# A change to a kernel

A Trainium2 kernel in Tile for eight cores. Each change is traced through the code before it is run; then its result is given, and at the end why.

## The inputs

From the reference program:

~~~python
kernel_name = 'mk_macaron_d1_jaxref_r8_df00b2'
~~~

The reference program's inputs, by name, type and shape, before any split over the cores:

~~~text
L0_attn_x: bfloat16 [4, 512, 128]
L0_attn_Wq: bfloat16 [128, 128]
L0_attn_Wk: bfloat16 [128, 128]
L0_attn_Wv: bfloat16 [128, 128]
L0_ffn_ln1_g: bfloat16 [128]
L0_ffn_ln1_b: bfloat16 [128]
L0_ffn_ln2_g: bfloat16 [128]
L0_ffn_ln2_b: bfloat16 [128]
L0_ffn_wq: bfloat16 [128, 128]
L0_ffn_bq: bfloat16 [128]
L0_ffn_wk: bfloat16 [128, 128]
L0_ffn_bk: bfloat16 [128]
L0_ffn_wv: bfloat16 [128, 128]
L0_ffn_bv: bfloat16 [128]
L0_ffn_wo: bfloat16 [128, 128]
L0_ffn_bo: bfloat16 [128]
L0_ffn_gate_w: bfloat16 [128, 8]
L0_ffn_gate_b: bfloat16 [8]
L0_ffn_w1: bfloat16 [8, 128, 512]
L0_ffn_b1: bfloat16 [8, 512]
L0_ffn_w2: bfloat16 [8, 512, 128]
L0_ffn_b2: bfloat16 [8, 128]
~~~

## The kernel

This version passes the check below.

~~~python
import math
import concourse.bass as bass
from concourse import mybir
from concourse.libnrt import (
    TRN2_NUM_CORES_PER_NODE as NODE,
    PhysicalAddress,
    get_dma_mask_from_physical,
    logical_to_physical_core_id,
)
from concourse.kernels.custom_comms.operand import DstId, remote_transfer
F32 = mybir.dt.float32
F16 = mybir.dt.float16
BF = mybir.dt.bfloat16
I32 = mybir.dt.int32
U32 = mybir.dt.uint32
A = mybir.ActivationFunctionType
O = mybir.AluOpType
X = mybir.AxisListType.X
EPS = 1e-5
SH = 0.25
NEG = -30000.0
C1 = 35.0
RMAX, RMIN = 1e30, 1e-30
TINY = 1e-37
W2 = 8
ISQ8 = 1.0 / math.sqrt(8.0)
ISQ128 = 1.0 / math.sqrt(128.0)
NE = 8
E = mybir.EngineType
def input_shard_spec():
    return {}
def _arms(tc, engines):
    for arm in tc.SwitchCoreId(engines, n=2 * NODE):
        yield arm, arm.logical % 8
def _send(cc, arm, rank, sem, src, dst, n_eng):
    base = arm.logical - arm.logical % 8
    pd = logical_to_physical_core_id(base + rank, arm.node_id_4, trn_type="TRN2")
    m = get_dma_mask_from_physical(arm.pa.phys, pd)
    es = [e for e in range(16) if m >> e & 1][:n_eng]
    assert len(es) == n_eng
    pa = PhysicalAddress.from_phys(pd)
    cc.remote_dma_fused(
        [
            remote_transfer(
                dst_ids=[DstId(rid=pa.rid, pnc=pa.pnc)],
                dma_engine_mask=sum(1 << e for e in es),
                remote_sem=sem.sem,
                src=src,
                dst=dst,
            )
        ]
    )
QC = [0, 2]
PH = [[0, 1], [2, 3]]
class Kern:
    def __init__(self, tc, ins, out, cp, wp, ps_s, ps_m, ps_v):
        self.tc, self.nc, self.ins, self.out = tc, tc.nc, ins, out
        self.cp, self.wp, self.ps_s, self.ps_m, self.ps_v = cp, wp, ps_s, ps_m, ps_v
    def mps(self, shape, dt=F32):
        return self.ps_m.tile(shape, dt, tag="m", name="m")[:]
    def load(self):
        nc, tc, cp, ins = self.nc, self.tc, self.cp, self.ins
        p = lambda n: ins["L0_ffn_" + n]
        w = {n: cp.tile([128, 128], BF, name=n) for n in ("wk", "wq", "wv", "wo", "Wq", "Wk", "Wv")}
        self.w = w
        self.vb = cp.tile([128, 8], BF, name="vb")
        self.gw = cp.tile([128, 8], BF, name="gw")
        self.row = cp.tile([1, 128 + 8], BF, name="row")
        o = 0
        self.b1b = [cp.tile([128, 2048], BF, name=f"b1b{i}") for i in range(2)]
        self.b2n = cp.tile([8, 128], BF, name="b2n")
        self.bor, o = cp.tile([128, 128], BF, name="bor"), o + 128
        self.gbr = self.row[:, o : o + 8]
        self.w1 = [cp.tile([128, 4, 512], BF, name=f"w1{i}") for i in range(2)]
        self.w2 = cp.tile([128, 8, 4, 128], BF, name="w2")
        one = lambda ap: ap.rearrange("(o n) -> o n", o=1)
        col = lambda eng, i, n: eng.dma_start(out=self.vb[:, i : i + 1], in_=p(n)[:].rearrange("(p o) -> p o", o=1))
        xd = ins["L0_attn_x"]
        S, G = nc.sync, nc.gpsimd
        col(G, 2, "ln2_g")
        col(G, 3, "ln2_b")
        for arm, r in _arms(tc, [mybir.EngineType.SP]):
            h = r & 1
            for i, b in enumerate((h, 1 - h, 2 + h, 3 - h)):
                S.dma_start(out=self.xb[i][:], in_=xd[r // 2, b * 128 : b * 128 + 128, :])
                if i == 0:
                    col(S, 0, "ln1_g")
                    col(S, 1, "ln1_b")
                    col(S, 4, "bq")
                    S.dma_start(out=w["wk"][:], in_=p("wk")[:, :])
                    S.dma_start(out=w["wq"][:], in_=p("wq")[:, :])
        S.dma_start(out=w["wv"][:], in_=p("wv")[:, :])
        for i in range(2):
            S.dma_start(out=self.w1[i][:], in_=p("w1")[4 * i : 4 * i + 4, :, :].rearrange("e h f -> h e f"))
            S.dma_start(out=self.b1b[i][:], in_=one(p("b1")[4 * i : 4 * i + 4, :].flatten()).to_broadcast([128, 2048]))
        S.dma_start(out=w["wo"][:], in_=p("wo")[:, :])
        col(S, 5, "bv")
        S.dma_start(out=self.bor[:], in_=one(p("bo")[:]).to_broadcast([128, 128]))
        S.dma_start(out=self.gw[:], in_=p("gate_w")[:, :])
        S.dma_start(out=self.gbr, in_=one(p("gate_b")[:]))
        S.dma_start(out=self.w2[:], in_=p("w2")[:, :, :].rearrange("e (p c) h -> p e c h", c=4))
        S.dma_start(out=self.b2n[:], in_=p("b2")[:, :])
        for n in ("Wq", "Wk", "Wv"):
            S.dma_start(out=w[n][:], in_=ins["L0_attn_" + n][:, :])
    def consts(self):
        nc, tc, cp = self.nc, self.tc, self.cp
        G, V = nc.gpsimd, nc.vector
        nc.scalar.preload_act_table_set("natural_log_exp_and_others")
        mk = cp.tile([128, 4, 4], F16, name="mk")
        G.memset(mk[:], 1.0)
        G.affine_select(out=mk[:], in_=mk[:], compare_op=O.is_ge, fill=0.0, base=0, pattern=[[-8, 4], [-32, 4]], channel_multiplier=1)
        G.affine_select(out=mk[:], in_=mk[:], compare_op=O.is_ge, fill=0.0, base=7, pattern=[[8, 4], [32, 4]], channel_multiplier=-1)
        self.ident = cp.tile([128, 128], F16, name="ident")
        G.memset(self.ident[:], 1.0)
        G.affine_select(out=self.ident[:], in_=self.ident[:], compare_op=O.is_equal, fill=0.0, base=0, pattern=[[-1, 128]], channel_multiplier=1)
        self.warm = cp.tile([128, 512], F16, name="warm")
        V.memset(self.warm[:], 0.0)
        self.eps = cp.tile([128, 2], F32, name="epst")
        V.memset(self.eps[:, 0:1], EPS)
        V.memset(self.eps[:, 1:2], EPS * EPS)
        self.mc1 = cp.tile([128, 1], F32, name="mc1")
        V.memset(self.mc1[:], -C1)
        self.mh2 = cp.tile([128, 4], F32, name="mh2")
        V.memset(self.mh2[:], -0.5)
        self.one1 = cp.tile([1, 128], F16, name="one1")
        V.memset(self.one1[:], 1.0)
        self.onesh = cp.tile([1, 128], F16, name="onesh")
        V.memset(self.onesh[:], 1.0 / (128.0 * SH))
        self.R = cp.tile([128, 68], F32, name="R")
        V.memset(self.R[:], 1.0)
        self.vaugp = [[cp.tile([128, 2, 8, 2, 9], F16, name=f"vaug{f}{c}") for c in range(2)] for f in range(2)]
        self.vaug = [[self.vaugp[f][c // 2][:, c % 2] for c in range(4)] for f in range(2)]
        self.vaug2p = [cp.tile([128, 2, 129], F16, name=f"vaug2{c}") for c in range(2)]
        self.vaug2 = [self.vaug2p[c // 2][:, c % 2] for c in range(4)]
        for c in range(4):
            V.memset(self.vaug[0][c], 1.0)
        self.vec = cp.tile([128, 6], F32, name="vec")
        self.g1, self.b1, self.g2, self.b2, self.bq, self.bv = (self.vec[:, i : i + 1] for i in range(6))
        self.M = cp.tile([128, 16, 128], F16, name="M")
        self.mk = mk
    def masks(self, gs):
        for g in gs:
            self.nc.vector.tensor_copy(self.M[:, 4 * g : 4 * g + 4, :], self.mk[:, :, g].unsqueeze(2).to_broadcast([128, 4, 128]))
    def consts1(self):
        G = self.nc.gpsimd
        self.nc.vector.tensor_copy(self.vec[:, 0:2], self.vb[:, 0:2])
        G.tensor_copy(self.vec[:, 4:5], self.vb[:, 4:5])
    def consts2(self):
        nc, tc, cp = self.nc, self.tc, self.cp
        G, V = nc.gpsimd, nc.vector
        G.tensor_copy(self.vec[:, 2:4], self.vb[:, 2:4])
        self.identb = cp.tile([128, 128], BF, name="identb")
        G.tensor_copy(self.identb[:], self.ident[:])
        self.iot = cp.tile([128, 8], F32, name="iot")
        G.iota(self.iot[:], pattern=[[1, 8]], base=0, channel_multiplier=0, allow_small_or_imprecise_dtypes=True)
        self.mask0 = cp.tile([128, 2, 2, 128], F16, name="mask0")
        G.memset(self.mask0[:], 0.0)
        for i in range(2):
            G.affine_select(out=self.mask0[:, i, i, :], in_=self.mask0[:, i, i, :], compare_op=O.is_ge, fill=NEG, base=0, pattern=[[1, 128]], channel_multiplier=-1)
        for arm, r in _arms(tc, [mybir.EngineType.Pool]):
            h = r & 1
            G.memset(self.mask0[:, 0, 1, :], NEG if h else 0.0)
            G.memset(self.mask0[:, 1, 0, :], 0.0 if h else NEG)
        for c in range(4):
            G.memset(self.vaug2[c], 1.0)
            G.memset(self.vaug[1][c], 1.0)
    def fill(self, k):
        for _ in range(k):
            self.nc.tensor.matmul(self.spare, lhsT=self.warm[:, 0:128], rhs=self.warm[:, 0:128], start=False, stop=False, skip_group_check=True)
    def warm_up(self, k):
        for i in range(k):
            n = 512 if i == k - 1 or not i else 160
            self.nc.tensor.matmul(self.Vb[:, 0:n], lhsT=self.warm[:, 0:128], rhs=self.warm[:, 0:n], start=True, stop=True, skip_group_check=True)
    def prep_attn2(self):
        nc, cp = self.nc, self.cp
        t = self.mps([128, 2, 128], BF)
        nc.tensor.transpose(t[:, 0, :], self.w["Wq"][:], self.identb[:])
        nc.tensor.transpose(t[:, 1, :], self.w["Wk"][:], self.identb[:])
        wt = cp.tile([128, 2, 128], BF, name="wqkT")
        nc.vector.tensor_copy(wt[:], t[:])
        yield
        a = self.mps([128, 128])
        nc.tensor.matmul(a[:], lhsT=wt[:, 0, :], rhs=wt[:, 1, :], start=True, stop=True)
        self.A2 = cp.tile([128, 128], F16, name="A2")
        nc.vector.tensor_scalar(self.A2[:], a[:], ISQ128, None, op0=O.mult)
    def prep_out(self):
        nc, cp = self.nc, self.cp
        b = self.mps([128, 128])
        nc.tensor.matmul(b[:], lhsT=self.vb[:, 5:6].to_broadcast([128, 128]), rhs=self.w["wo"][:], start=True, stop=True)
        self.bo2 = cp.tile([128, 128], F32, name="bo2")
        nc.vector.tensor_tensor(self.bo2[:], b[:], self.bor[:], op=O.add)
    def prep_moe(self):
        nc, cp = self.nc, self.cp
        d = cp.tile([128, 1], F32, name="dcol")
        nc.gpsimd.tensor_scalar(d[:], self.b2, 1.0 / SH, None, op0=O.mult)
        nc.gpsimd.tensor_tensor(d[:], d[:], self.g2, op=O.subtract)
        nc.gpsimd.tensor_scalar(d[:], d[:], 1.0 / 128.0, None, op0=O.mult)
        D = cp.tile([128, 128], F16, name="Dm")
        nc.gpsimd.tensor_scalar(D[:], self.ident[:], self.g2, d[:], op0=O.mult, op1=O.add)
        self.W1 = [cp.tile([128, 512], F16, name=f"W1s{e}") for e in range(8)]
        self.GW = cp.tile([128, 8], F16, name="GWs")
        for e in range(8):
            c = self.mps([128, 512])
            nc.tensor.matmul(c[:], lhsT=D[:], rhs=self.w1[e // 4][:, e % 4, :], start=True, stop=True)
            nc.vector.scalar_tensor_tensor(self.W1[e][:], self.b1b[e // 4][:, e % 4 * 512 : e % 4 * 512 + 512], 1.0 / (128.0 * SH), c[:], op0=O.mult, op1=O.add)
            yield
            if e == 4:
                self.prep_out()
                for t in range(2):
                    self.plus_bo(self.s1, t)
        g = self.mps([128, 8])
        nc.tensor.matmul(g[:], lhsT=D[:], rhs=self.gw[:], start=True, stop=False)
        nc.tensor.matmul(g[:], lhsT=self.onesh[:], rhs=self.gbr, start=False, stop=True)
        nc.vector.tensor_copy(self.GW[:], g[:])
        yield
        yield from self.prep_attn2()
        yield
    def stats(self, mv, src, n=128):
        nc = self.nc
        st = self.wp.tile([128, 6], F32, tag="st", name="st", bufs=6)
        nc.vector.bn_stats(st[0:n], src)
        nc.vector.bn_aggr(mv, st[0:n])
    def rstd(self, out, var, n=128, k=1, double=False, act=True):
        nc = self.nc
        l = self.wp.tile([128, 4], F32, tag="ln", name="ln", bufs=8)[0:n, 0:k]
        if act:
            bias = self.eps[0:n, 1:2] if double else self.eps[0:n, 0:1]
            nc.scalar.activation(l, var, A.Ln, scale=1.0 + EPS if double else 1.0, bias=bias)
            nc.scalar.activation(out, l, A.Exp, scale=-0.5)
        else:
            if double:
                nc.vector.tensor_scalar(l, var, 1.0 + EPS, EPS * EPS, op0=O.mult, op1=O.add)
            else:
                nc.vector.tensor_scalar(l, var, EPS, None, op0=O.add)
            nc.gpsimd.tensor_tensor(out, l, self.mh2[0:n, 0:k], op=O.pow)
    def new_ffn(self, f, xs, qc, tag=""):
        cp = self.cp
        s = type("S", (), {})()
        s.f, s.xs, s.qc = f, xs, qc
        s.kTp = [cp.tile([128, 2, 128], F16, name=f"kT{tag}{f}{c}") for c in range(2)]
        s.kT = [s.kTp[c // 2][:, c % 2] for c in range(4)]
        s.Q = [cp.tile([128, 16, 128], F16, name=f"Q{tag}{f}{t}") for t in range(len(qc))]
        s.h0 = [cp.tile([128, 128], F32, name=f"h0{tag}{f}{t}") for t in range(len(qc))]
        s.tag = tag
        s.st, s.sums, s.ready = {}, {}, set()
        return s
    def front_mv(self, s, cs):
        k = len(cs)
        s.var = getattr(s, "var", {})
        mv = self.cp.tile([128, k, 2], F32, name=f"mvf{s.tag}{s.f}{cs[0]}")
        r = self.cp.tile([128, k], F32, name=f"rf{s.tag}{s.f}{cs[0]}")
        r0 = self.cp.tile([128, k], F32, name=f"r0f{s.tag}{s.f}{cs[0]}")
        for i, c in enumerate(cs):
            self.stats(mv[:, i, :], s.xs[c])
            s.var[c] = mv[:, i, 1:2]
            s.st[c] = (mv[:, i, 0:1], r[:, i : i + 1], r0[:, i : i + 1])
        s.sums[cs[0]] = mv, r, r0
    def front_rstd(self, s, cs, act):
        k = len(cs)
        mv, r, r0 = s.sums[cs[0]]
        self.rstd(r[:], mv[:, :, 1], k=k, double=True, act=act)
        self.rstd(r0[:], mv[:, :, 1], k=k, act=act)
    def front_stats(self, s, cs, act):
        self.front_mv(s, cs)
        self.front_rstd(s, cs, act)
    def front(self, s, c, act, between=None):
        nc, wp = self.nc, self.wp
        s.ready.add(c)
        x = s.xs[c]
        mu, r1, r0 = s.st[c]
        xn = wp.tile([128, 128], F16, tag="xnf", name="xnf", bufs=4)
        nc.vector.tensor_scalar(xn[:], x, mu, r1, op0=O.subtract, op1=O.mult)
        tp = self.mps([128, 128], F16)
        nc.tensor.transpose(tp[:], xn[:], self.ident[:])
        if between:
            between()
        hnT = wp.tile([128, 128], F16, tag="hnT", name="hnT", bufs=3)
        if act:
            nc.scalar.activation(hnT[:], tp[:], A.Identity, scale=self.g1, bias=self.b1)
        else:
            nc.vector.tensor_scalar(hnT[:], tp[:], self.g1, self.b1, op0=O.mult, op1=O.add)
        qt = s.qc.index(c) if c in s.qc else None
        n = 128 if qt is not None else 0
        kq = self.mps([128, 2, 128])
        if n:
            nc.tensor.matmul(kq[:, 0, 0:n], lhsT=self.w["wq"][:], rhs=hnT[:, 0:n], start=True, stop=True)
        nc.tensor.matmul(kq[:, 1, :], lhsT=self.w["wk"][:], rhs=hnT[:], start=True, stop=True)
        if between:
            self.warm_up(W2)
        if n:
            qb = wp.tile([128, 128], F16, tag="qb", name="qb")
            nc.vector.tensor_scalar(qb[:], kq[:, 0, 0:n], self.bq, ISQ8, op0=O.add, op1=O.mult)
        if act:
            nc.scalar.copy(s.kT[c], kq[:, 1, :])
        else:
            nc.vector.tensor_copy(s.kT[c], kq[:, 1, :])
        if n:
            self.heads(s, qt, qb, (0, 1))
        v = self.mps([128, 128])
        nc.tensor.matmul(v[:], lhsT=hnT[:], rhs=self.w["wv"][:], start=True, stop=True)
        nc.vector.tensor_copy(self.vaug[s.f][c][:, :, :, 0:8], v[:].rearrange("p (a h d) -> p a h d", h=2, d=8))
        if n:
            nc.gpsimd.tensor_scalar(s.h0[qt][:], x[0:n], mu[0:n], r0[0:n], op0=O.subtract, op1=O.mult)
            self.plus_bo(s, qt)
        if n:
            self.heads(s, qt, qb, (2, 3))
    def scores(self, s, qt, c, gp):
        nc = self.nc
        S = self.ps_s.tile([128, 2, 512], F32, tag="S", name="S")
        for gg in range(2):
            h = 4 * (2 * gp + gg)
            nc.tensor.matmul(S[:, gg, :], lhsT=s.kT[c], rhs=s.Q[qt][:, h : h + 4, :].rearrange("p j q -> p (j q)"), start=True, stop=True)
        return S
    def exp(self, S):
        P = self.wp.tile([128, 8, 128], BF, tag="P", name="P", bufs=6)
        self.nc.scalar.activation(P[:].rearrange("p h q -> p (h q)"), S[:].rearrange("p g q -> p (g q)"), A.Exp, bias=self.mc1[:])
        return P
    def weigh(self, s, qt, c, gp, P):
        nc = self.nc
        va = self.vaug[s.f][c].rearrange("p a h e -> p a (h e)")
        for i in range(8):
            pr, hp = 4 * gp + i // 2, i % 2
            nc.tensor.matmul(self.pv[qt][:, pr, 9 * hp : 9 * hp + 9], lhsT=P[:, i, :], rhs=va[:, pr, 8 * hp : 8 * hp + 9], start=False, stop=False, skip_group_check=True)
    def stream(self, s, order, streams):
        S = []
        rest = list(order)
        def ahead(n):
            while len(S) < n and rest and rest[0][1] in s.ready:
                S.append(self.scores(s, *rest.pop(0)))
        if self.ahead:
            S, rest = self.ahead, rest[len(self.ahead) :]
        for i, st in enumerate(order):
            P = self.exp(S.pop(0))
            ahead(2)
            self.weigh(s, *st, P)
            streams(i)
            ahead(2)
    def tail(self, s, qt, dst):
        for _ in self.chain(s, qt, True):
            pass
        C = self.ch
        C.acc = self.add_b2(self.mhT(C.g), C.acc)
        for e in range(8):
            m = self.mps([128, 4, 128])
            self.mid(m, e, C.xsT)
            C.acc = self.combine(e, self.down(e, self.relu(m, False))[:], C.g, C.acc, dst)
    def chain(self, s, qt, act):
        nc, wp = self.nc, self.wp
        pv = self.pv[qt % 2]
        c0 = s.f * 32 + qt % 2 * 16
        rec = self.R[:, c0 : c0 + 16].rearrange("p (a h) -> p a h", h=2)
        nc.vector.reciprocal(rec, pv[:, :, 8:10])
        on = wp.tile([128, 8, 2, 8], F16, tag="on", name="on")
        nc.vector.tensor_tensor(on[:], pv.rearrange("p a (h e) -> p a h e", h=2)[:, :, :, 0:8], rec.unsqueeze(3).to_broadcast([128, 8, 2, 8]), op=O.mult)
        yield
        tp = self.mps([128, 128], F16)
        nc.tensor.transpose(tp[:], on[:].rearrange("p a h d -> p (a h d)"), self.ident[:])
        oT = wp.tile([128, 128], F16, tag="oT", name="oT")
        nc.vector.tensor_copy(oT[:], tp[:])
        yield
        pr = self.mps([128, 128])
        nc.tensor.matmul(pr[:], lhsT=oT[:], rhs=self.w["wo"][:], start=True, stop=True)
        xff = wp.tile([128, 128], F32, tag="xff", name="xff")
        nc.vector.tensor_tensor(xff[:], pr[:], s.h0[qt][:], op=O.add)
        mv = wp.tile([128, 2], F32, tag="mv2", name="mv2")
        self.stats(mv[:], xff[:])
        r2 = wp.tile([128, 1], F32, tag="r2", name="r2")
        self.rstd(r2[:], mv[:, 1:2], act=act)
        yield
        xn2 = wp.tile([128, 128], F16, tag="xn2", name="xn2")
        nc.vector.tensor_scalar(xn2[:], xff[:], mv[:, 0:1], r2[:], op0=O.subtract, op1=O.mult)
        yield
        tp2 = self.mps([128, 128], F16)
        nc.tensor.transpose(tp2[:], xn2[:], self.ident[:])
        xsT = wp.tile([128, 128], F16, tag="xsT", name="xsT")
        nc.vector.tensor_scalar(xsT[:], tp2[:], SH, None, op0=O.add)
        yield
        g = self.onehot(self.gate(xsT))
        base = self.base(s, qt, xff)
        if s.f == 0 and not s.tag:
            nc.vector.memset(self.V[:, qt, :], TINY)
        self.ch = type("C", (), dict(xsT=xsT, g=g, acc=base[:]))
    def new_pair(self):
        return self.ps_s.tile([128, 2, 4, 128], F32, tag="S", name="S")
    def head_experts(self, dst):
        C = self.ch
        yield
        C.m = {e: self.mps([128, 4, 128]) for e in range(2)}
        for e in range(2):
            self.mid(C.m[e], e, C.xsT)
        C.r0 = self.relu(C.m[0], False)
        yield
        yield
        self.both(C, 2)
    def both(self, C, e):
        t = self.new_pair()
        for i in range(2):
            C.m[e + i] = t[:, i]
            self.mid(t[:, i], e + i, C.xsT)
    def down_over(self, C, e, mr):
        for c in range(4):
            self.nc.tensor.matmul(C.m[e][:, 0, :], lhsT=mr[:, c, :], rhs=self.w2[:, e, c, :], start=(c == 0), stop=(c == 3))
    def add(self, C, e, dst):
        C.acc = self.combine(e, C.m[e][:, 0, :], C.g, C.acc, dst)
    def together(self, C, s, dst, hooks=()):
        ch = self.chain(s, 1, True)
        go = lambda: next(ch, None)
        R = {0: C.r0}
        relu = lambda e, act=True: R.update({e: self.relu(C.m[e], act)})
        down = lambda e: self.down_over(C, e, R[e])
        add = lambda e: self.add(C, e, dst)
        go()
        for h in hooks[:1]:
            h()
        relu(1)
        down(0)
        go()
        add(0)
        mhT = self.mhT(C.g)
        down(1)
        relu(2)
        t = self.new_pair()
        C.m.update({4: t[:, 0], 5: t[:, 1]})
        self.mid(t[:, 0], 4, C.xsT)
        relu(3)
        add(1)
        relu(4)
        go()
        down(2)
        self.mid(t[:, 1], 5, C.xsT)
        down(3)
        add(2)
        add(3)
        relu(5)
        down(4)
        go()
        t = self.new_pair()
        C.m.update({6: t[:, 0], 7: t[:, 1]})
        self.mid(t[:, 0], 6, C.xsT)
        go()
        self.mid(t[:, 1], 7, C.xsT)
        relu(6)
        add(4)
        go()
        for h in hooks[1:]:
            h()
        down(5)
        relu(7)
        C.acc = self.add_b2(mhT, C.acc)
        add(5)
        down(6)
        N = self.ch
        N.m = {}
        self.both(N, 0)
        down(7)
        add(6)
        add(7)
        return N
    def mid(self, m, e, xsT):
        for c in range(4):
            self.nc.tensor.matmul(m[:, c, :], lhsT=self.W1[e][:, c::4], rhs=xsT[:], start=True, stop=True)
    def gate(self, xsT):
        lg = self.mps([128, 8])
        self.nc.tensor.matmul(lg[:], lhsT=xsT[:], rhs=self.GW[:], start=True, stop=True)
        return lg
    def onehot(self, lg):
        nc, wp = self.nc, self.wp
        lgs = wp.tile([128, 8], F32, tag="lgs", name="lgs")
        nc.vector.tensor_copy(lgs[:], lg)
        mx = wp.tile([128, 8], F32, tag="mx", name="mx")
        nc.vector.max(mx[:], lgs[:])
        ix = wp.tile([128, 8], U32, tag="ix", name="ix")
        nc.vector.max_index(ix[:], mx[:], lgs[:])
        ixf = wp.tile([128, 1], F32, tag="ixf", name="ixf")
        nc.gpsimd.tensor_copy(ixf[:], ix[:, 0:1])
        mh = wp.tile([128, 8], F32, tag="mh", name="mh")
        nc.gpsimd.tensor_scalar(mh[:], self.iot[:], ixf[:], 0.5, op0=O.is_equal, op1=O.mult)
        mh16 = wp.tile([128, 8], F16, tag="mh16", name="mh16")
        nc.gpsimd.tensor_copy(mh16[:], mh[:])
        return mh, mh16
    def base(self, s, qt, xff):
        base = self.wp.tile([128, 128], F32, tag="base", name="base")
        self.nc.vector.scalar_tensor_tensor(base[:], xff[:], 0.5, s.xs[s.qc[qt]], op0=O.mult, op1=O.add)
        return base
    def relu(self, m, on_act):
        mr = self.wp.tile([128, 4, 128], F16, tag="mr", name="mr", bufs=6)
        if on_act:
            self.nc.scalar.activation(mr[:], m, A.Relu)
        else:
            self.nc.vector.tensor_scalar(mr[:], m, 0.0, None, op0=O.max)
        return mr
    def down(self, e, mr):
        y = self.mps([128, 128])
        for c in range(4):
            self.nc.tensor.matmul(y[:], lhsT=mr[:, c, :], rhs=self.w2[:, e, c, :], start=(c == 0), stop=(c == 3))
        return y
    def combine(self, e, y, g, acc, dst):
        nxt = dst if e == 7 else self.wp.tile([128, 128], F32, tag="acc", name="acc", bufs=4)[:]
        self.nc.vector.scalar_tensor_tensor(nxt, y, g[0][:, e : e + 1], acc, op0=O.mult, op1=O.add)
        return nxt
    def mhT(self, g):
        mt = self.mps([8, 128], F16)
        self.nc.tensor.transpose(mt[:], g[1][:], self.ident[:])
        mhT = self.wp.tile([8, 128], F16, tag="mhT", name="mhT")
        self.nc.vector.tensor_copy(mhT[:], mt[:])
        return mhT
    def add_b2(self, mhT, acc):
        bs = self.mps([128, 128])
        self.nc.tensor.matmul(bs[:], lhsT=mhT[:], rhs=self.b2n[:], start=True, stop=True)
        a2 = self.wp.tile([128, 128], F32, tag="acc", name="acc", bufs=4)
        self.nc.vector.tensor_tensor(a2[:], bs[:], acc, op=O.add)
        return a2[:]
    def moe_beside(self, C, dst):
        relus = lambda e: [self.relu(C.m[e + i], True) for i in range(2)]
        def downs(e, mr):
            for i in range(2):
                self.down_over(C, e + i, mr[i])
        def adds(e):
            for i in range(2):
                self.add(C, e + i, dst)
        r0 = relus(0)
        self.both(C, 2)
        mhT = self.mhT(C.g)
        yield
        r2 = relus(2)
        downs(0, r0)
        yield
        adds(0)
        self.both(C, 4)
        yield
        downs(2, r2)
        r4 = relus(4)
        yield
        adds(2)
        self.both(C, 6)
        yield
        downs(4, r4)
        C.acc = self.add_b2(mhT, C.acc)
        r6 = relus(6)
        yield
        adds(4)
        downs(6, r6)
        yield
        adds(6)
    def moe_wide(self, C, dst, hook):
        base, xsT, g = C.acc, C.xsT, C.g
        mids = dict(C.m)
        def mid2(e):
            m = self.ps_s.tile([128, 2, 4, 128], F32, tag="S", name="S")
            for i in range(2):
                mids[e + i] = m[:, i]
                self.mid(m[:, i], e + i, xsT)
        mid2(2)
        if hook:
            hook()
        mr = {}
        r = lambda e, a: mr.update({e: self.relu(mids[e], a)})
        r(0, True)
        r(2, False)
        y0 = self.down(0, mr[0])
        r(1, True)
        r(3, False)
        y1 = self.down(1, mr[1])
        mid2(4)
        y2 = self.down(2, mr[2])
        acc = self.combine(0, y0[:], g, base, dst)
        acc = self.combine(1, y1[:], g, acc, dst)
        mhT = self.mhT(g)
        mid2(6)
        r(4, True)
        y3 = self.down(3, mr[3])
        acc = self.combine(2, y2[:], g, acc, dst)
        r(5, True)
        y4 = self.down(4, mr[4])
        acc = self.combine(3, y3[:], g, acc, dst)
        acc = self.add_b2(mhT, acc)
        r(6, True)
        y5 = self.down(5, mr[5])
        acc = self.combine(4, y4[:], g, acc, dst)
        r(7, True)
        y6 = self.down(6, mr[6])
        acc = self.combine(5, y5[:], g, acc, dst)
        y7 = self.down(7, mr[7])
        acc = self.combine(6, y6[:], g, acc, dst)
        self.combine(7, y7[:], g, acc, dst)
    def sps(self, shape, dt=F32):
        t = self.ps_s.tile([128, 2, 512], F32, tag="S", name="S")
        n = math.prod(shape[1:])
        return (t[:, 0, 0:n] if dt == F32 else t[:, 0, 0 : n // 2].bitcast(dt)).rearrange("p (a b) -> p a b", a=shape[1])
    def attn2_x(self, ph, ps):
        nc, wp = self.nc, self.wp
        cs = PH[ph]
        mv = wp.tile([128, 2, 2], F32, tag="mv1", name="mv1")
        r = wp.tile([128, 2], F32, tag="r1", name="r1")
        for i, c in enumerate(cs):
            self.stats(mv[:, i, :], self.x1[c][:])
        self.rstd(r[:], mv[:, :, 1], k=2)
        tp = ps([128, 2, 128], F16)
        for i, c in enumerate(cs):
            xn = wp.tile([128, 128], F16, tag="xnf", name="xnf", bufs=4)
            nc.vector.tensor_scalar(xn[:], self.x1[c][:], mv[:, i, 0:1], r[:, i : i + 1], op0=O.subtract, op1=O.mult)
            nc.tensor.transpose(tp[:, i, :], xn[:], self.ident[:])
        nc.vector.tensor_copy(self.xTp[ph][:], tp)
    def attn2(self, ph, ps, wait):
        nc, wp = self.nc, self.wp
        cs = PH[ph]
        mv = wp.tile([128, 2, 2], F32, tag="mv1", name="mv1")
        r = wp.tile([128, 2], F32, tag="r1", name="r1")
        self.stats(mv[:, 0, :], self.x1[cs[0]][:])
        wait()
        yield
        self.stats(mv[:, 1, :], self.x1[cs[1]][:])
        self.rstd(r[:], mv[:, :, 1], k=2)
        yield
        xns = []
        for i, c in enumerate(cs):
            xn = wp.tile([128, 128], F16, tag="xnf", name="xnf", bufs=4)
            nc.vector.tensor_scalar(xn[:], self.x1[c][:], mv[:, i, 0:1], r[:, i : i + 1], op0=O.subtract, op1=O.mult)
            xns.append(xn)
        yield
        tp = ps([128, 2, 128], F16)
        for i in range(2):
            nc.tensor.transpose(tp[:, i, :], xns[i][:], self.ident[:])
        nc.vector.tensor_copy(self.xTp[ph][:], tp)
        yield
        g = ps([128, 2, 128])
        xT = self.xTp[ph][:].rearrange("p a q -> p (a q)")
        nc.tensor.matmul(g.rearrange("p a q -> p (a q)"), lhsT=self.A2[:], rhs=xT, start=True, stop=True)
        GT = wp.tile([128, 256], F16, tag="GT", name="GT")
        nc.scalar.copy(GT[:], g.rearrange("p a q -> p (a q)"))
        v = ps([128, 2, 128])
        for i, c in enumerate(cs):
            nc.tensor.matmul(v[:, i, :], lhsT=self.xT[c], rhs=self.w["Wv"][:], start=True, stop=True)
        yield
        P = wp.tile([128, 4, 256], BF, tag="P2", name="P2")
        if ph == 0:
            S = [ps([128, 2, 256])]
        else:
            t = self.ps_s.tile([128, 2, 512], F32, tag="S", name="S")
            S = [t[:, i, :].rearrange("p (a b) -> p a b", a=2) for i in range(2)]
        nc.tensor.matmul(S[-1].rearrange("p a b -> p (a b)"), lhsT=self.ident[:], rhs=self.mask0[:].rearrange("p a b q -> p (a b q)"), start=True, stop=False, skip_group_check=True)
        for kp, Sp in zip(PH[: ph + 1], S):
            for i, k in enumerate(kp):
                nc.tensor.matmul(Sp[:, i, :], lhsT=self.xT[k], rhs=GT[:], start=Sp is not S[-1], stop=True, skip_group_check=True)
        nc.vector.tensor_copy(self.vaug2p[ph][:, :, 0:128], v)
        yield
        nc.scalar.activation(P[:, 0 : 2 * ph + 2, :], S[0] if ph == 0 else t[:].rearrange("p c (a b) -> p (c a) b", a=2), A.Exp)
        yield
        o = self.mps([128, 2, 129])
        for i, c in enumerate(cs):
            for k in range(cs[-1] + 1):
                nc.tensor.matmul(o[:, i, :], lhsT=P[:, k, i * 128 : i * 128 + 128], rhs=self.vaug2[k], start=(k == 0), stop=(k == cs[-1]))
        rec = self.R[:, 64 + cs[0] : 66 + cs[0]]
        nc.vector.reciprocal(rec, o[:, :, 128])
        for i, c in enumerate(cs):
            nc.vector.scalar_tensor_tensor(self.x2[c][:], o[:, i, 0:128], rec[:, i : i + 1], self.x1[c][:], op0=O.mult, op1=O.add)
        yield
    def front2(self, s, ph, act):
        nc, wp = self.nc, self.wp
        cs = PH[ph]
        self.front_mv(s, cs)
        mv, r, r0 = s.sums[cs[0]]
        self.rstd(r[:], mv[:, :, 1], k=2, double=True, act=act)
        yield
        xns = [self.norm(s, c) for c in cs]
        yield
        tp = self.mps([128, 2, 128], F16)
        for i in range(2):
            nc.tensor.transpose(tp[:, i, :], xns[i][:], self.ident[:])
        h = wp.tile([128, 2, 128], F16, tag="hnTp", name="hnTp")
        if act:
            nc.scalar.activation(h[:], tp[:], A.Identity, scale=self.g1, bias=self.b1)
        else:
            nc.vector.tensor_scalar(h[:], tp[:], self.g1, self.b1, op0=O.mult, op1=O.add)
        yield
        yield from self.front_rest(s, ph, h, act)
    def norm(self, s, c):
        x = s.xs[c]
        mu, r1, r0 = s.st[c]
        xn = self.wp.tile([128, 128], F16, tag="xnf", name="xnf", bufs=4)
        self.nc.vector.tensor_scalar(xn[:], x, mu, r1, op0=O.subtract, op1=O.mult)
        return xn
    def first(self, s, qt):
        c = s.qc[qt]
        mu, r1, r0 = s.st[c]
        l = self.wp.tile([128, 1], F32, tag="l0", name="l0")
        self.nc.gpsimd.tensor_scalar(l[:], s.var[c], EPS, None, op0=O.add)
        self.nc.gpsimd.tensor_tensor(r0, l[:], self.mh2[:, 0:1], op=O.pow)
        self.nc.gpsimd.tensor_scalar(s.h0[qt][:], s.xs[c], mu, r0, op0=O.subtract, op1=O.mult)
    def plus_bo(self, s, qt):
        self.nc.gpsimd.tensor_tensor(s.h0[qt][:], s.h0[qt][:], self.bo2[:], op=O.add)
    def start(self, s, order):
        nc, wp = self.nc, self.wp
        V, T, S = nc.vector, nc.tensor, nc.scalar
        fold = lambda c0: self.rstd(s.sums[c0][1][:], s.sums[c0][0][:, :, 1], k=s.sums[c0][0].shape[1], double=True)
        self.front_mv(s, [0])
        fold(0)
        self.masks([1])
        xn = self.norm(s, 0)
        tp = self.mps([128, 128], F16)
        T.transpose(tp[:], xn[:], self.ident[:])
        self.consts1()
        self.masks([2, 3])
        self.warm_up(5)
        self.front_mv(s, [1])
        h0 = wp.tile([128, 128], F16, tag="hnT", name="hnT", bufs=3)
        S.activation(h0[:], tp[:], A.Identity, scale=self.g1, bias=self.b1)
        fold(1)
        self.front_mv(s, [2, 3])
        kq = [self.mps([128, 128]) for _ in range(2)]
        T.matmul(kq[0][:], lhsT=self.w["wk"][:], rhs=h0[:], start=True, stop=True)
        T.matmul(kq[1][:], lhsT=self.w["wq"][:], rhs=h0[:], start=True, stop=True)
        self.warm_up(W2 - 3)
        xn = self.norm(s, 1)
        S.copy(s.kT[0], kq[0][:])
        qb = wp.tile([128, 128], F16, tag="qb", name="qb")
        V.tensor_scalar(qb[:], kq[1][:], self.bq, ISQ8, op0=O.add, op1=O.mult)
        tp = self.mps([128, 128], F16)
        T.transpose(tp[:], xn[:], self.ident[:])
        self.warm_up(3)
        h1 = wp.tile([128, 128], F16, tag="hnT", name="hnT", bufs=3)
        S.activation(h1[:], tp[:], A.Identity, scale=self.g1, bias=self.b1)
        fold(2)
        self.heads(s, 0, qb, (0, 1))
        k1 = self.mps([128, 128])
        T.matmul(k1[:], lhsT=self.w["wk"][:], rhs=h1[:], start=True, stop=True)
        S.copy(s.kT[1], k1[:])
        self.ahead = [self.scores(s, *order[0])]
        self.heads(s, 0, qb, (2, 3))
        self.ahead.append(self.scores(s, *order[1]))
        V.memset(self.V, TINY)
        xn = [self.norm(s, c) for c in (2, 3)]
        v = self.mps([128, 2, 128])
        for i, h in enumerate((h0, h1)):
            T.matmul(v[:, i, :], lhsT=h[:], rhs=self.w["wv"][:], start=True, stop=True)
        tp = self.mps([128, 2, 128], F16)
        for i in range(2):
            T.transpose(tp[:, i, :], xn[i][:], self.ident[:])
        h = wp.tile([128, 2, 128], F16, tag="hnTp", name="hnTp")
        V.tensor_scalar(h[:], tp[:], self.g1, self.b1, op0=O.mult, op1=O.add)
        self.values(s, 0, v)
        self.rest = h
        s.ready.update((0, 1))
        self.consts2()
        self.first(s, 0)
    def values(self, s, ph, v):
        va = self.vaugp[s.f][ph][:].rearrange("p c a h e -> p (c a h) e")
        self.nc.vector.tensor_copy(va[:, :, 0:8], v[:].rearrange("p c (a d) -> p (c a) d", d=8))
    def front_rest(self, s, ph, h, act):
        nc, wp = self.nc, self.wp
        qt = s.qc.index(PH[ph][0])
        k = self.mps([128, 2, 128])
        q = self.mps([128, 128])
        nc.tensor.matmul(k[:].rearrange("p a q -> p (a q)"), lhsT=self.w["wk"][:], rhs=h[:].rearrange("p a q -> p (a q)"), start=True, stop=True)
        nc.tensor.matmul(q[:], lhsT=self.w["wq"][:], rhs=h[:, 0, :], start=True, stop=True)
        if act:
            nc.scalar.copy(s.kTp[ph][:], k)
        else:
            nc.vector.tensor_copy(s.kTp[ph][:], k)
        s.ready.update(PH[ph])
        qb = wp.tile([128, 128], F16, tag="qb", name="qb")
        nc.vector.tensor_scalar(qb[:], q[:], self.bq, ISQ8, op0=O.add, op1=O.mult)
        yield
        self.heads(s, qt, qb, (0, 1))
        v = self.mps([128, 2, 128])
        for i in range(2):
            nc.tensor.matmul(v[:, i, :], lhsT=h[:, i, :], rhs=self.w["wv"][:], start=True, stop=True)
        yield
        self.heads(s, qt, qb, (2, 3))
        self.values(s, ph, v)
        self.first(s, qt)
        if s.f:
            self.plus_bo(s, qt)
        yield
    def heads(self, s, qt, qb, gs):
        for g in gs:
            hs = slice(4 * g, 4 * g + 4)
            eng = self.nc.vector if qt == 0 or s.tag else self.nc.gpsimd
            eng.tensor_tensor(s.Q[qt][:, hs, :], qb[:].unsqueeze(1).to_broadcast([128, 4, 128]), self.M[:, hs, :], op=O.mult)
    def forward(self):
        nc, tc, cp = self.nc, self.tc, self.cp
        self.x1 = [cp.tile([128, 128], F32, name=f"x1{c}") for c in range(4)]
        self.x2 = [cp.tile([128, 128], F32, name=f"x2{c}") for c in range(4)]
        self.xTp = [cp.tile([128, 2, 128], F16, name=f"xT{c}") for c in range(2)]
        self.xT = [self.xTp[c // 2][:, c % 2] for c in range(4)]
        res = [cp.tile([128, 128], BF, name=f"res{t}") for t in range(2)]
        allr = [cp.tile([128, 8, 128], BF, name=f"allr{t}") for t in range(2)]
        bad = cp.tile([1, 1], F32, name="bad")
        allf = cp.tile([1, 8], F32, name="allf")
        self.xb = [cp.tile([128, 128], BF, name=f"xb{i}") for i in range(4)]
        x1 = self.x1
        xdst = [x1[1][:], x1[3][:]]
        self.Vb = self.ps_v.tile([128, 512], F32, name="V")
        self.V = self.Vb[:, 0:320].rearrange("p (t n) -> p t n", t=2)
        self.spare = self.Vb[:, 384:512]
        self.pv = [self.V[:, i, :].rearrange("p (a e) -> p a e", e=20) for i in range(2)]
        with tc.collective(replica_groups=[list(range(8))], shared_outs=xdst + [a[:] for a in allr] + [allf[:]], sems=5) as cc:
            def send1(qt):
                for arm, r in _arms(tc, [mybir.EngineType.Pool]):
                    _send(cc, arm, r ^ 1, cc.sems[qt], x1[QC[qt]][:], xdst[qt], 16)
            def flag_part():
                hi = cp.tile([128, 68], F32, name="f_hi")
                lo = cp.tile([128, 68], F32, name="f_lo")
                nc.gpsimd.tensor_scalar(hi[:], self.R[:], RMAX, None, op0=O.is_gt)
                nc.gpsimd.tensor_scalar(lo[:], self.R[:], RMIN, None, op0=O.is_lt)
                nc.gpsimd.tensor_tensor(hi[:], hi[:], lo[:], op=O.add)
                self.f_hi, self.f_lo = hi, lo
            def send_flag():
                hi, lo = self.f_hi, self.f_lo
                nc.vector.tensor_reduce(lo[:, 0:1], hi[:], axis=X, op=O.max)
                nc.gpsimd.tensor_reduce(bad[:], lo[:, 0:1], axis=mybir.AxisListType.XYZWC, op=O.max)
                for arm, r in _arms(tc, [mybir.EngineType.Pool]):
                    _send(cc, arm, 0, cc.sems[4], bad[:], allf[:, r : r + 1], 1)
            flag = cp.tile([1, 1], I32, name="flag")
            self.flag = flag
            def take_flags():
                for arm, r in _arms(tc, [mybir.EngineType.Pool]):
                    if r == 0:
                        cc.wait_inc(cc.sems[4], 8, acquire=[allf[:]])
                        nc.gpsimd.tensor_reduce(flag[:], allf[:], axis=mybir.AxisListType.XYZWC, op=O.max)
                    else:
                        nc.gpsimd.memset(flag[:], 0)
            def send2(qt):
                for arm, r in _arms(tc, [mybir.EngineType.Pool]):
                    _send(cc, arm, 0, cc.sems[2 + qt], res[qt][:], allr[qt][:, r, :], NE)
            xs1 = [t[:] for t in self.xb]
            self.s1 = s1 = self.new_ffn(0, xs1, QC)
            s2 = self.new_ffn(1, [t[:] for t in self.x2], QC)
            def wait1(qt):
                cc.wait_inc(cc.sems[qt], 16, acquire=[xdst[qt]])
            def chain_prep():
                for g in (self.front_rest(s1, 1, self.rest, False), self.prep_moe()):
                    yield from g
            def queue(*items):
                def run(i):
                    for at, g in items:
                        if i >= at:
                            next(g, None)
                return run
            def then(*gens):
                for g in gens:
                    yield from g()
            order = [(t, c, gp) for t in range(2) for c in range(4) for gp in range(2)]
            ALL = {E.DVE, E.Activation, E.PE, E.Pool, E.SP}
            with tc.manual_schedule(engines=ALL):
                self.consts()
                self.load()
                self.warm_up(25)
                self.masks([0])
                self.start(s1, order)
            X1 = x1[QC[0]][:]
            MAN = {E.DVE, E.Activation, E.PE}
            with tc.manual_schedule(engines=MAN):
                self.stream(s1, order, queue((7, then(lambda: self.chain(s1, 0, False), lambda: self.head_experts(X1))), (0, chain_prep())))
                C1 = self.together(self.ch, s1, X1)
            send1(0)
            with tc.manual_schedule(engines=MAN):
                a0 = self.attn2(0, self.mps, lambda: wait1(0))
                moe = self.moe_beside(C1, x1[QC[1]][:])
                a1 = self.attn2(1, self.sps, lambda: wait1(1))
                f0 = self.front2(s2, 0, True)
                f1 = self.front2(s2, 1, False)
                def go(*gens):
                    for g in gens:
                        next(g, None)
                go(moe, a0, moe, a0, moe, a0, moe, a0, moe, a0, moe, a0, moe, a0, moe)
            send1(1)
            with tc.manual_schedule(engines=MAN):
                go(a0, a1, f0, f0, f0, a1, f0, a1, a1, f0, a1)
                self.ahead = []
                go(a1, a1)
                ahead = [self.scores(s2, *order[0])]
                go(f0)
                ahead.append(self.scores(s2, *order[1]))
                self.ahead = ahead
                self.stream(
                    s2,
                    order,
                    queue((0, a1), (0, f1), (1, f1), (7, then(lambda: self.chain(s2, 0, False), lambda: self.head_experts(res[0][:])))),
                )
                C2 = self.together(self.ch, s2, res[0][:], (flag_part, send_flag))
            send2(0)
            with tc.manual_schedule(engines={E.PE, E.DVE, E.Activation, E.Pool}):
                self.moe_wide(C2, res[1][:], take_flags)
            send2(1)
            for arm, r in _arms(tc, [mybir.EngineType.Pool, mybir.EngineType.SP]):
                if r == 0:
                    for qt in range(2):
                        n, lo = 128, 256 * qt
                        cc.wait_inc(cc.sems[2 + qt], 8 * NE, acquire=[allr[qt][:]])
                        for h in range(2):
                            nc.sync.dma_start(
                                out=self.out[:, lo + h * n : lo + h * n + n, :].rearrange("b p f -> p b f"),
                                in_=allr[qt][:, h::2, :],
                            )
    def safe_softmax(self, S, nk, m0, P):
        nc, wp = self.nc, self.wp
        m = wp.tile([128, 2], F32, tag="sm", name="sm")
        nc.vector.tensor_reduce(m[:, 0:m0], S, axis=X, op=O.max)
        n = wp.tile([128, 2], F32, tag="sn", name="sn")
        nc.vector.tensor_scalar(n[:, 0:m0], m[:, 0:m0], -1.0, None, op0=O.mult)
        for i in range(m0):
            nc.scalar.activation(P[:, i, :], S[:, i, :], A.Exp, bias=n[:, i : i + 1])
    def safe_T(self, P, nk):
        nc, wp = self.nc, self.wp
        t = self.mps([128, 4, 128], F16)
        for c in range(nk):
            nc.tensor.transpose(t[:, c, :], P[:, c * 128 : c * 128 + 128], self.ident[:])
        T = wp.tile([128, 4, 128], F16, tag="sT", name="sT")
        nc.vector.tensor_copy(T[:, 0:nk, :], t[:, 0:nk, :])
        return T
    def safe_ffn(self, s, dst, after):
        nc, wp = self.nc, self.wp
        self.front_stats(s, [0, 1, 2, 3], True)
        for c in range(4):
            self.front(s, c, False)
        for qt in range(4):
            pv = self.pv[qt % 2]
            nc.vector.memset(self.V[:, qt % 2, :], 0.0)
            for pr in range(8):
                S = self.ps_s.tile([128, 2, 512], F32, tag="S", name="S")
                for hp in range(2):
                    for c in range(4):
                        nc.tensor.matmul(S[:, hp, c * 128 : c * 128 + 128], lhsT=s.Q[qt][:, 2 * pr + hp, :], rhs=s.kT[c], start=True, stop=True)
                P = wp.tile([128, 2, 512], F16, tag="sP", name="sP")
                self.safe_softmax(S[:], 512, 2, P)
                for hp in range(2):
                    T = self.safe_T(P[:, hp, :], 4)
                    for c in range(4):
                        va = self.vaug[s.f][c].rearrange("p a h e -> p a (h e)")
                        nc.tensor.matmul(pv[:, pr, 9 * hp : 9 * hp + 9], lhsT=T[:, c, :], rhs=va[:, pr, 8 * hp : 8 * hp + 9], start=False, stop=False, skip_group_check=True)
            self.tail(s, qt, dst(qt))
            after(qt)
    def safe(self):
        nc, tc, cp, wp = self.nc, self.tc, self.cp, self.wp
        rows = [0, 1, 2, 3]
        xd = self.ins["L0_attn_x"]
        v = nc.values_load(self.flag[0:1, 0:1], min_val=0, max_val=2)
        with tc.If(v != 0):
            mask = cp.tile([128, 128], F32, name="smask")
            nc.gpsimd.memset(mask[:], 0.0)
            nc.gpsimd.affine_select(out=mask[:], in_=mask[:], compare_op=O.is_ge, fill=NEG, base=0, pattern=[[-1, 128]], channel_multiplier=1)
            xs = [cp.tile([128, 128], BF, name=f"sx{c}") for c in rows]
            s1 = self.new_ffn(0, [t[:] for t in xs], rows, "s")
            s2 = self.new_ffn(1, [t[:] for t in self.x2], rows, "s")
            with tc.For_i(0, 4, 1) as b:
                for c in rows:
                    nc.sync.dma_start(out=xs[c][:], in_=xd[bass.ds(b, 1), c * 128 : c * 128 + 128, :].rearrange("b p f -> p (b f)"))
                self.safe_ffn(s1, lambda qt: self.x1[qt][:], lambda qt: None)
                for ph in range(2):
                    self.attn2_x(ph, self.mps)
                for c in rows:
                    t = self.mps([128, 128])
                    nc.tensor.matmul(t[:], lhsT=self.xT[c], rhs=self.w["Wv"][:], start=True, stop=True)
                    nc.vector.tensor_copy(self.vaug2[c][:, 0:128], t[:])
                    g = self.mps([128, 128])
                    nc.tensor.matmul(g[:], lhsT=self.A2[:], rhs=self.xT[c], start=True, stop=True)
                    GT = wp.tile([128, 128], F16, tag="sG", name="sG")
                    nc.vector.tensor_copy(GT[:], g[:])
                    S = self.ps_s.tile([128, 2, 512], F32, tag="S", name="S")
                    for k in range(c + 1):
                        nc.tensor.matmul(S[:, 0, k * 128 : k * 128 + 128], lhsT=GT[:], rhs=self.xT[k], start=True, stop=True)
                    diag = S[:, 0, c * 128 : c * 128 + 128]
                    nc.vector.tensor_tensor(diag, diag, mask[:], op=O.add)
                    nk = 128 * (c + 1)
                    P = wp.tile([128, 2, 512], F16, tag="sP", name="sP")
                    self.safe_softmax(S[:, 0:1, 0:nk], nk, 1, P[:, 0:1, 0:nk])
                    T = self.safe_T(P[:, 0, :], c + 1)
                    o = self.mps([128, 129])
                    for k in range(c + 1):
                        nc.tensor.matmul(o[:], lhsT=T[:, k, :], rhs=self.vaug2[k], start=(k == 0), stop=(k == c))
                    rec = wp.tile([128, 1], F32, tag="srec", name="srec")
                    nc.vector.reciprocal(rec[:], o[:, 128:129])
                    nc.vector.scalar_tensor_tensor(self.x2[c][:], o[:, 0:128], rec[:], self.x1[c][:], op0=O.mult, op1=O.add)
                ro = [wp.tile([128, 128], BF, tag="sro", name="sro", bufs=4) for _ in rows]
                self.safe_ffn(
                    s2,
                    lambda qt: ro[qt][:],
                    lambda qt: nc.sync.dma_start(out=self.out[bass.ds(b, 1), qt * 128 : qt * 128 + 128, :].rearrange("b p f -> p (b f)"), in_=ro[qt][:]),
                )
def kernel(tc, ins, outs):
    nc = tc.nc
    PS = bass.MemoryType.PSUM
    with (
        tc.tile_pool(name="cp", bufs=1) as cp,
        tc.tile_pool(name="wp", bufs=2) as wp,
        tc.tile_pool(name="ps_s", bufs=2, space=PS) as ps_s,
        tc.tile_pool(name="ps_m", bufs=3, space=PS) as ps_m,
        tc.tile_pool(name="ps_v", bufs=1, space=PS) as ps_v,
    ):
        k = Kern(tc, ins, outs[0], cp, wp, ps_s, ps_m, ps_v)
        k.forward()
        k.safe()
~~~

## The check

Each version is built for the chip and then run in the instruction-level simulator with its race detector on. The run must end, and the outputs must be finite and agree with the reference within bounds. A version can fail by a data race, a semaphore race, a deadlock, NaN or inf, wrong values, a read of memory that it has not written, or a refusal by the build. The simulator fills memory that was never written with NaN and refuses most reads of bytes that still belong to an earlier tile. Tile gives a tile its slot at its first write; tiles of one tag take their slots in the order in which the code first writes them, while other ready work may be reordered; a deadlock over slots is found when the kernel is built. The race detector takes semaphore waits and drains, with what follows from them, as order. Queue order serves between TensorE's matmuls and transposes, except in the row-tile case below; on another engine it does not order a compute instruction's write after an earlier compute instruction's read, whatever the distance. It also counts as data races, when nothing orders them, two engines on one PSUM bank and 32-partition quadrant, reads included; two matmuls from different row tiles of one tiling mode into one bank and quadrant; and two Pool instructions in which different Q7 cores both read or both write the same 16 partitions, the cores being counted from each operand's start partition. A wait on an engine's compute instruction covers its earlier compute instructions. Most reads of SBUF or PSUM bytes last written under another tensor's name are refused, padding included.

## Change 1, to the kernel above

~~~diff
--- before.py
+++ after.py
@@ -208,6 +208,7 @@
                 self.prep_out()
                 for t in range(2):
                     self.plus_bo(self.s1, t)
+                yield
         g = self.mps([128, 8])
         nc.tensor.matmul(g[:], lhsT=D[:], rhs=self.gw[:], start=True, stop=False)
         nc.tensor.matmul(g[:], lhsT=self.onesh[:], rhs=self.gbr, start=False, stop=True)
@@ -390,8 +391,6 @@
             self.mid(C.m[e], e, C.xsT)
         C.r0 = self.relu(C.m[0], False)
         yield
-        yield
-        self.both(C, 2)
     def both(self, C, e):
         t = self.new_pair()
         for i in range(2):
@@ -414,44 +413,44 @@
             h()
         relu(1)
         down(0)
-        go()
-        add(0)
-        mhT = self.mhT(C.g)
-        down(1)
-        relu(2)
+        self.both(C, 2)
         t = self.new_pair()
         C.m.update({4: t[:, 0], 5: t[:, 1]})
         self.mid(t[:, 0], 4, C.xsT)
+        add(0)
+        go()
+        relu(2)
         relu(3)
+        relu(4)
+        self.fill(3)
+        go()
+        down(1)
+        mhT = self.mhT(C.g)
+        self.mid(t[:, 1], 5, C.xsT)
+        down(2)
+        down(3)
         add(1)
-        relu(4)
+        add(2)
+        relu(5)
         go()
-        down(2)
-        self.mid(t[:, 1], 5, C.xsT)
-        down(3)
-        add(2)
         add(3)
-        relu(5)
+        self.fill(3)
+        go()
+        self.both(C, 6)
+        relu(6)
+        relu(7)
         down(4)
-        go()
-        t = self.new_pair()
-        C.m.update({6: t[:, 0], 7: t[:, 1]})
-        self.mid(t[:, 0], 6, C.xsT)
-        go()
-        self.mid(t[:, 1], 7, C.xsT)
-        relu(6)
-        add(4)
         go()
         for h in hooks[1:]:
             h()
         down(5)
-        relu(7)
-        C.acc = self.add_b2(mhT, C.acc)
+        add(4)
         add(5)
-        down(6)
         N = self.ch
         N.m = {}
         self.both(N, 0)
+        down(6)
+        C.acc = self.add_b2(mhT, C.acc)
         down(7)
         add(6)
         add(7)
~~~

### Trace

1. The hunks, in order.
 - `prep_moe`: a `yield` joins the `if e == 4:` block, after the `plus_bo` loop. It changes which stream step each later part of `prep_moe` falls on (W1s5 to W1s7, `GWs`, `wqkT`, `A2`; tag m).
 - `head_experts`: the last `yield` and `self.both(C, 2)` go (tag S pair for experts 2 and 3).
 - `together`: `both(C, 2)` and a reordering of `mid`, `relu`, `down_over`, `add`, `go` and the pairs; two `self.fill(3)` write `self.spare`, columns 384:512 of the V bank.

2. Generator positions for the first stream. The call is `queue((7, then(lambda: self.chain(s1, 0, False), ...)), (0, chain_prep()))`. `run(i)` walks the items in order, so at any i the chain item advances before `chain_prep`. `order` has 16 entries, so i runs 0 to 15.

3. The chain side. `chain` yields after `on`, after `oT`, after `r2`, after `xn2` and after `xsT`: five yields. Its first advance is at i=7, so these fall at i=7, 8, 9, 10, 11. The sixth advance, at i=12, runs `g = self.onehot(self.gate(xsT))`. `gate` issues `matmul(lg[:], lhsT=xsT[:], rhs=self.GW[:], ...)`.

4. The `chain_prep` side. `front_rest` yields three times, at i=0, 1, 2. At i=3 it ends and `prep_moe` does e=0, then e=1 at 4, e=2 at 5, e=3 at 6, e=4 at 7. Before the change, i=8 did `prep_out`, both `plus_bo` and e=5; e=6 was at 9, e=7 at 10, and `nc.vector.tensor_copy(self.GW[:], g[:])` at 11, one step ahead of the gate.

5. With the new yield, i=8 stops after `plus_bo`. Then e=5 is at 9, e=6 at 10, e=7 at 11, and the `GW` copy at 12. Does the indentation put the yield inside the `if`? It has 16 spaces, level with `self.prep_out()`, so it fires once, at e=4.

6. Both meet at i=12. The chain item goes first, so the `gate` matmul is written before the two matmuls into `g` and before `tensor_copy(self.GW[:], ...)`. Could another line fill `GW` earlier? `self.GW = cp.tile([128, 8], F16, name="GWs")` only names it, and the copy is its sole writer. The tile exists as an attribute, so Python raises nothing. The block is under `manual_schedule` with PE and DVE in `MAN`, and a tracker of earlier accesses has no earlier write to order the read after. The gate therefore reads bytes that were never written.

7. Does `plus_bo` still precede its reader? `chain` adds `s.h0[qt][:]` on its third advance, i=9; `plus_bo` is at i=8. That closes. W1s0 and W1s1, used by `head_experts` at i=13, were written at i=3 and 4. `A2` is complete at i=14, before `attn2`. These are sound.

8. Shortened `head_experts`: at i=12 it reaches its first yield, at 13 it does the mids and `C.r0`, at 14 it ends; i=15 gets None from `next(g, None)`. No S pair is held at the end of the stream.

9. S slots in `together`, two of them. `both(C, 2)` and the 4/5 pair take both. `both(C, 6)` needs the 2/3 pair released, and `add(2)` and `add(3)` stand before it. `self.both(N, 0)` needs the 4/5 pair, and `add(4)` and `add(5)` stand before it. No cycle there.

10. Tag m, three slots: experts 0 and 1 hold two. `add(0)` frees one before the second chain's transpose; `mhT` comes while expert 1 is still held until `add(1)`, with the other two slots cycling through evacuated tiles from a free pool. It closes.

11. `fill`: are the spare columns initialised? `warm_up` ends with n=512 and `start=True`, writing zeros there. `fill` uses zero operands with `start=False`, so the PSUM page's warning on `first_mm` clearing a whole bank's bits does not bite. The `chain` reads of `pv` on VectorE share this bank; the fills come later in code, and same-bank pairs on two engines are serialised by the dependency tracking. No fault.

12. Weighing: the premature read of `GWs` is fixed by program order and happens on every schedule; nothing else found competes with it. The forecast is a refusal at the gate matmul for reading never-written memory. NaN logits are the next way the same fault could show, and a build refusal is less likely.

Verdict before the run: it reads memory that it has not written, or goes out of bounds (chance of passing: 4 in 100).

### Result

The version read memory that it had not written, or went out of bounds.

~~~text
concourse.bass_interp.WorkerFailure: Worker process crashed during simulation: 1 (exit code 1), 2 (exit code 1), 3 (exit code 1), 4 (exit code 1), 5 (exit code 1), 6 (exit code 1), 7 (exit code 1), 8 (exit code 1)
Worker 1 raised RuntimeError: Attempt to read data for sbuf tensor GWs_3268 (id: 116) accessed memory that's uninitialized
(The other workers' errors are in this exception's `raised`, and on stderr.)
~~~

## Trying a fix

Step 6 found this fault: the message's `GWs_3268` is the tile `GWs`, held as `self.GW`, and all eight workers crashed, worker 1 at its uninitialized read. The repair must write the copy before the gate at i=12. Listing `chain_prep()` first in `queue` does so and keeps the new `yield`.

~~~diff
--- before.py
+++ after.py
@@ -851,5 +851,5 @@
             MAN = {E.DVE, E.Activation, E.PE}
             with tc.manual_schedule(engines=MAN):
-                self.stream(s1, order, queue((7, then(lambda: self.chain(s1, 0, False), lambda: self.head_experts(X1))), (0, chain_prep())))
+                self.stream(s1, order, queue((0, chain_prep()), (7, then(lambda: self.chain(s1, 0, False), lambda: self.head_experts(X1)))))
                 C1 = self.together(self.ch, s1, X1)
             send1(0)
~~~

At i=12 the `GWs` copy now comes before the gate matmul; each item keeps its steps. Tag m still holds at most experts 0 and 1, with a third slot for tiles that are read at once. Six `go()` calls still finish the second chain, and each new S pair follows the adds that free its slot. The main risk is a fault hidden so far in `together`, such as `fill` sharing the V bank with VectorE reads, which Tile should serialise. Chance of passing: 86 in 100.

The patched version passed the check.

The pass confirms that `GWs` is written before the gate reads it, a cure with the added `yield` kept; the patched version was not run on a chip. It gives up the chain's place ahead of the preparation from i=7. Starting the chain at 8 should also serve: gate at 13, end at 15. The forecast's "each new S pair follows the adds that free its slot" fits only the 6/7 pair and the next chain's pair: the 2/3 and 4/5 pairs precede `add(0)` and take slots freed by the stream's last `exp` reads.

## Why change 1 failed

The rule is about order in the code: Tile derives dependencies from the accesses already made to a tile, so it can order a read only behind a write that the code issued before it. In the passing kernel expert 5 shared i=8 with `prep_out`, which put the copy one trip ahead of the gate. A chip would be harmed too (not run), since the gate would multiply by leftover SBUF bytes and could choose wrong experts.

The trace in hindsight. Steps 3 to 6 decided it, and the recount bears them out, as it does steps 7 and 8. The failing result settled step 6's question whether another line fills `GW` in time. It also showed that the build found no deadlock over slots, as steps 9 and 10 expected, since the version reached the simulator. It left the `fill` check of step 11 open. The patched version's pass settles that: it keeps those lines of `together` as changed, and no second fault showed.

To carry over. When a yield is added to or removed from one of several generators advanced in turn, recount the trip on which each shared tile is written and first read, including which generator goes first within a trip.
